# A change to a kernel

A Trainium2 kernel in raw Bass. Each change is traced through the code before it is run; then its result is given, and at the end why.

## The inputs

From the reference program:

~~~python
kernel_name = 'mk_seq_preln_d1_jaxref_r8_572a75'
~~~

The reference program's inputs, by name, type and shape:

~~~text
L0_attn_x: float32 [8, 1024, 128]
L0_attn_Wq: float32 [1024, 128]
L0_attn_Wk: float32 [1024, 128]
L0_attn_Wv: float32 [1024, 128]
L0_attn_Wg: float32 [8, 128]
L0_attn_bg: float32 [8]
L0_attn_Wdl: float32 [96, 128]
L0_attn_Lparam: float32 [8, 12]
L0_attn_Wo: float32 [128, 1024]
L0_attn_ln_g: float32 [128]
L0_attn_ln_b: float32 [128]
L0_ffn_Wg: float32 [128, 8]
L0_ffn_bg: float32 [8]
L0_ffn_We: float32 [8, 128, 128]
L0_ffn_be: float32 [8, 128]
~~~

## The kernel

This version passes the check below. Parts that the changes do not touch are left out, as marked.

~~~python
from contextlib import ExitStack
import numpy as np
import concourse.bass as bass
from concourse import mybir
P = 128
B, T, D = 8, 1024, 128
H = 8
LV = 12
E = 8
NC = T // P
NH = B * H
NLV = 11
LOW = 8
HIGH = NLV - LOW
# ... lines 15 to 36 left out
for _j in range(NC):
    for _lo in (0, T // 2):
        _a = max(_j * P, _lo)
        if _a < _lo + T // 2:
            GROUPS.append((_j, _a, _lo + T // 2))
NG = len(GROUPS)
UNITS = [[(0, 0, 8)], [(1, 1, 7)], [(2, 2, 6)], [(4, 4, 4), (5, 5, 3)], [(3, 3, 5)]]
NU = len(UNITS)
CONST = {}
_at = 0
for _name, _n in (("ma0", NTA * P), ("ma1", NTA * P), ("mb1", NTB * P), ("mb2", NTB * P), ("mb4", NTB * P),
                  ("m9", P), ("m10", P), ("ident", P), ("tri", P), ("suf", P), ("first", E), ("off", TA)):
# ... lines 49 to 51 left out
NMASK = CONST["ident"][0]
NCST = NCONST
def constants():
# ... lines 55 to 79 left out
    put("m9", np.broadcast_to(l_b[:, 0] == 9, (KB, P)))
    put("m10", np.broadcast_to(l_b[:, 0] == 10, (KB, P)))
    put("ident", row[None, :] == row[:, None])
    put("tri", row[:, None] <= row[None, :])
    put("suf", row[:, None] > row[None, :])
    out[:, CONST["first"][0]:CONST["first"][1]] = E - np.arange(E)
    return out
def program(nc, x, Wq, Wk, Wv, Wg, bg, Wdl, Lparam, Wo, ln_g, ln_b, fWg, fbg, fWe, fbe, masks, table, out):
    m_dram = nc.dram_tensor("m_scratch", [H, P, 2, P], F32, kind="Internal").ap()
    n_dram = nc.dram_tensor("n_scratch", [H // 2, P, 2, 2, P], F32, kind="Internal").ap()
    ea_dram = nc.dram_tensor("ea_scratch", [B, H * LOW, 2, T], F16, kind="Internal").ap()
    eb_dram = nc.dram_tensor("eb_scratch", [B, H * HIGH, 2, T], F16, kind="Internal").ap()
    with ExitStack() as outer:
        def sb(name, shape, dt=F32):
# ... lines 94 to 100 stand in the diff
        fwg2 = sb("fwg2", [P, 2 * E], F32R)
        wcat_hi = sb("wcat_hi", [P, NLOG], F32R)
        wcat_lo = sb("wcat_lo", [P, NLOG], F32R)
        def c(name, rows_=P):
            return cst[0:rows_, CONST[name][0] - NMASK:CONST[name][1] - NMASK]
# ... lines 106 to 112 stand in the diff
NA = LAG + 1
Q_U, NV = 2, 4
FULL = [g for g, (_j, _a, _b) in enumerate(GROUPS) if _b - _a == P]
SPLIT = [g for g in range(NG) if g not in FULL]
FULL_KEYS = [GROUPS[g][0] for g in FULL]
SLOTS = H * NG
HALF = T // 2
HC = NC // 2
NA_ROWS = LOW * H
NE_ROWS = NLV * H
HALF_B = TB // 2
LAST_XB = (5, 13)
NGATE = 18
CHAIN_TILE = 6
# ... lines 127 to 132 left out
PE_MORE = {10: [('Y', 0)], 24: [('Y', 1)], 74: [('T', 0)], 88: [('Z', 0)], 104: [('T', 1)], 122: [('X', 0)],
# ... lines 134 to 136 left out
           318: [('H', 12), ('H', 11)], 326: [('H', 13)], 353: [('H', 14)], 369: [('H', 15)]}
DVE_MORE = {13: [('t_stat', 2), ('t_stat', 1), ('t_stat', 0)], 20: [('t_stat', 3)], 21: [('o', 1)],
            32: [('stat1', 1)], 40: [('stat1', 2), ('stat1', 0)], 48: [('stat1', 3)], 77: [('t_low', 0)],
            92: [('z', 0), ('stat2', 0), ('stat2', 1)], 96: [('stat2', 2)], 97: [('stat2', 3)], 124: [('t_low', 1)],
            132: [('x_low', 0)], 137: [('x_low', 1)], 140: [('z', 1), ('gate', 0)], 152: [('gate', 1)],
            172: [('gate', 2)], 180: [('gate', 3)], 181: [('up', 0)], 189: [('softplus', 0)],
            192: [('softplus', 1), ('guard', 0)], 201: [('sums', 0)], 208: [('log', 0)], 209: [('log', 1)],
            212: [('up', 1)], 221: [('decay', 0)], 225: [('l_low', 0), ('up', 2)], 236: [('up', 3)],
            244: [('l_low', 1)], 245: [('up', 4)], 260: [('up', 5)], 276: [('up', 6)], 277: [('up', 7)],
            296: [('up', 8)], 309: [('up', 9)], 320: [('up', 10), ('up', 11)], 324: [('up', 12)], 332: [('up', 13)],
            352: [('up', 14)], 376: [('up', 15)], 383: [('o', 0)]}
ACT_MORE = {6: [('y', 0)], 24: [('y', 1)], 46: [('t_apply', 3)], 49: [('t_apply', 1)], 52: [('t_apply', 2)],
            69: [('t_apply', 0)], 74: [('t_high', 0)], 112: [('apply2', 0)], 118: [('t_high', 1)],
            121: [('apply2', 2)], 122: [('x_high', 0)], 126: [('x_high', 1)], 140: [('abs', 0), ('num', 0)],
# ... lines 151 to 158 stand in the diff
              "EL": (DVE_MORE, "l_low"), "X": (DVE_MORE, "x_low"), "L": (DVE_MORE, "gate"), "H": (DVE_MORE, "up")}
def slot_pieces(n, place):
    b, h = divmod(n, H)
    base = 4 * NG * n
    out = []
    if place in Q_AT and 0 < n < NH - 1:
        out.append((("q", n + 1, Q_AT[place]), base + [k for k in Q_OUT if Q_OUT[k] == Q_AT[place]][0]))
    if n % 2 and place in V_AT and n + 1 < NH:
        out.append((("v", (n + 1) // 2, V_AT[place]), base + [k for k in V_LOW if V_LOW[k] == V_AT[place]][0]))
    for kind, i in PE_MORE.get(4 * NG * h + place, ()):
        table, name = LAST_TAKER[kind]
        at = 4 * NG * H * b + [k for k in table if (name, i) in table[k]][0]
        if kind in TOKEN_PIECES and b + 1 < B:
            out.append(((kind, b + 1, i), at))
        if kind not in TOKEN_PIECES and b:
            out.append(((kind, b - 1, i), at))
    return out
FIRST_PIECES = [("C", 0, 0), ("R", 0, 0), ("T", 0, 0), ("T", 0, 1), ("Z", 0, 0), ("Z", 0, 1), ("G", 0, 0),
                ("EL", 0, 0), ("EL", 0, 1), ("q", 0, 0), ("q", 0, 1), ("v", 0, 0), ("v", 0, 1), ("v", 0, 2), ("v", 0, 3),
                ("q", 1, 0), ("q", 1, 1)]
LAST_PIECES = [("Y", B - 1, 0), ("Y", B - 1, 1), ("X", B - 1, 0), ("X", B - 1, 1), ("L", B - 1, 0)]
LAST_SIDE = ((3,), (2, 3))
LAST_CHAIN = 5
AUX_AT = {}
_count, _until = [0, 0], [-1000, -999]
_order = [(p, -99 + _i) for _i, p in enumerate(FIRST_PIECES)]
_order += [p for _n in range(NH) for _g in range(4 * NG) for p in slot_pieces(_n, _g)]
_order += [(p, 4 * NH * NG + _i) for _i, p in enumerate(LAST_PIECES)]
for _p, _at in _order:
    _k = 0 if _until[0] < _until[1] else 1
    AUX_AT[_p] = (len(AUX_AT), _k, _count[_k])
# ... lines 190 to 196 stand in the diff
            return ctx.enter_context(nc.sbuf_tensor(name, shape, dt))
        def pb(name, shape):
            return ctx.enter_context(nc.psum_tensor(name, shape, F32))
        def sem(name):
            return ctx.enter_context(nc.semaphore(name))
        xt_hi = [sb(f"xt_hi{k}", [P, T], F32R) for k in range(2)]
        xt_lo = [sb(f"xt_lo{k}", [P, T], F32R) for k in range(2)]
        mt = [sb(f"mt{k}", [P, 2, P], F32R) for k in range(2)]
        nt = sb("nt", [P, 2, 2, P], F32R)
        ra = [sb(f"ra{k}", [P, NTA, TA, NC], F16) for k in range(2)]
        rb = [sb(f"rb{k}", [KB, NTB, TB, NC], F16) for k in range(2)]
        q_hi = [sb(f"q_hi{k}", [P, T], F32R) for k in range(2)]
        q_lo = [sb(f"q_lo{k}", [P, T], F32R) for k in range(2)]
        v_all = sb("v_all", [P, 2, 3, NC, P], F32R)
# ... lines 211 to 234 left out
        late = sb("late", [P, 2, T])
        x2t = sb("x2t", [P, 2, T], F32R)
# ... lines 237 to 240 left out
        yt = late[:, 0, :]
# ... lines 242 to 253 left out
        wcr = first_use(W1 + 4 * WD, P, NLOG)
        row1 = first_use(W1 + 4 * WD + P, NLOG + 2 * P + E, 1)
        m_two, n_two = (two[:, :, :].rearrange("p a n -> p (a n)").rearrange("p (h k n) -> p h k n", h=H, k=2)
                        for two in (late, x2t))
        o_ps = pb("o_ps", [P, T])
        s_ps = pb("s_ps", [P, 2, 512])
        l_ps = pb("l_ps", [P, 2, 512])
        aux = pb("aux", [P, 2, 512])
        pm = pn = o_ps
        l2_ps = o_ps[:, :].rearrange("p (f c) -> p f c", f=2)
        last_banks = [s_ps[:, 0, :], s_ps[:, 1, :], l_ps[:, 0, :], l_ps[:, 1, :], o_ps[:, 0:512], o_ps[:, 512:], aux[:, 0, :],
                      aux[:, 1, :]]
        NB = len(last_banks)
        side = [w_all[:, k * T:(k + 1) * T].rearrange("p (i c) -> p i c", c=P) for k in range(3)]
        pt = s_ps[:, :, :].rearrange("p a n -> p (a n)")
        mask_in, n_in = sem("mask_in"), sem("n_in")
        s_qk, s_vo, s_we, s_cst, s_ones = (sem(n) for n in ("s_qk", "s_vo", "s_we", "s_cst", "s_ones"))
        s_lw, s_row, s_exp = sem("s_lw"), sem("s_row"), sem("s_exp")
        s_consts, s_m, s_wot, s_wotc, s_n, s_wet = (sem(n) for n in ("s_consts", "s_m", "s_wot", "s_wotc", "s_n", "s_wet"))
        s_hi, s_lo, s_mst, s_nst = (sem(n) for n in ("s_hi", "s_lo", "s_mst", "s_nst"))
        s_cat, s_rows, s_fwg, s_wes, s_wetc = (sem(n) for n in ("s_cat", "s_rows", "s_fwg", "s_wes", "s_wetc"))
        ra_in, rb_in, m_in = ([sem(f"{n}{k}") for k in range(2)] for n in ("ra_in", "rb_in", "m_in"))
# ... lines 276 to 282 stand in the diff
        e = {k: sem(f"e_{k}") for k in ("x_in xb st1 mv1 ve1 rs1 r0 r1 x1 st2 mv2 ve2 rs2 ms2 sh2 x20 x21 hi gate gexp gates "
                                        "chain total last h_full h_act h_chain side").split()}
        out_done = [sem(f"out_done{f}") for f in range(2)]
        RA_IN, RB_IN, EL = TA * 16, TB * 16, 4 * 16
        lng = rows[:, NLOG:NLOG + P]
        lnb = rows[:, NLOG + P:NLOG + 2 * P]
        fb = rows[:, NLOG + 2 * P:NLOG + 2 * P + E]
        halves = [slice(f * HC, (f + 1) * HC) for f in range(2)]
        def bank(piece):
            return aux[:, AUX_AT[piece][1], :]
        def freed(piece):
            return aux_free[AUX_AT[piece][1]]
        def wait_full(eng, piece):
            eng.wait_ge(aux_full, AUX_AT[piece][0] + 1)
        def wait_taken(eng, piece):
            eng.wait_ge(freed(piece), AUX_AT[piece][2] + 1)
        def part_of(n, g):
            return n * len(SPLIT) + SPLIT.index(g) + 1
        def v_ring(p):
            r0, r1 = (2 * p) % 3, (2 * p + 1) % 3
            return (slice(r0, r0 + 2), False) if r1 > r0 else (slice(0, 3, 2), True)
        def tiles_of(part):
            return slice(0, NC) if part is None else halves[part]
# ... lines 306 to 317 left out
        def store_el_part(eng, b, part):
            src = (elt_hi, elt_lo)[part]
            eng.dma_start(ea_dram[b, :, part], src[0:NA_ROWS, :]).then_inc(t["stored"], 16)
            eng.dma_start(eb_dram[b, :, part], src[NA_ROWS:NE_ROWS, :]).then_inc(t["stored"], 16)
        def load_ra(eng, n, qs):
            b, h = divmod(n, H)
            for q in qs:
                eng.dma_start(ra[n % 2][q * 2 * LOW:(q + 1) * 2 * LOW, :, q, :],
                              ea_dram[b, h * LOW:(h + 1) * LOW, :, q * T // TA:(q + 1) * T // TA]
                              .rearrange("l r (t i) -> (l r) t i", i=NC)).then_inc(ra_in[n % 2], 16)
        def load_rb(eng, n, qs):
            b, h = divmod(n, H)
            for q in qs:
                eng.dma_start(rb[n % 2][q * 2 * HIGH:(q + 1) * 2 * HIGH, :, q, :],
                              eb_dram[b, h * HIGH:(h + 1) * HIGH, :, q * T // TB:(q + 1) * T // TB]
# ... lines 333 to 336 left out
        def mean_var(dve, b, part, stats, mv, ve, s_st, s_mv, s_ve):
            tiles = tiles_of(part)
            base = b * MEAN_VAR + (MEAN_VAR if part else 0)
# ... lines 340 to 344 left out
            dve.wait_ge(s_mv, base + 3)
# ... lines 346 to 349 left out
            dve.wait_ge(s_mv, base + MEAN_VAR)
            dve.tensor_tensor(ve[:, tiles], mv[:, 4, tiles], mv[:, 5, tiles], ALU.add).then_inc(s_ve, parts(part))
        def pool_mean_var(pool, b, stats, mv, ve, s_st, s_mv, s_ve):
            base = b * MEAN_VAR
# ... lines 354 to 356 left out
            pool.wait_ge(s_mv, base + 2)
            pool.tensor_scalar(mv[:, 0, :], mv[:, 1, :], -0.5, None, ALU.mult).then_inc(s_mv, 1)
            pool.tensor_scalar(mv[:, 5, :], mv[:, 3, :], 1.0 / D, EPS, ALU.mult, ALU.add).then_inc(s_mv, 1)
            pool.wait_ge(s_mv, base + 4)
            pool.tensor_tensor(mv[:, 2, :], stats[:, :, 1], mv[:, 0, :], ALU.add).then_inc(s_mv, 1)
            pool.wait_ge(s_mv, base + 5)
            pool.tensor_tensor(mv[:, 4, :], mv[:, 2, :], mv[:, 2, :], ALU.mult).then_inc(s_mv, 1)
            pool.wait_ge(s_mv, base + MEAN_VAR)
# ... lines 365 to 374 left out
        with nc.Block() as block:
            @block.sync
            def _(sp):
                def load_x(b):
                    if b:
                        sp.wait_ge(t["stored"], EL * b)
                    sp.dma_start(tx[:, :, :], x[b].rearrange("(i t) c -> t i c", i=NC)).then_inc(t["x_in"], 16)
# ... lines 382 to 387 left out
                def load_levels(n):
                    if n >= 2:
                        sp.wait_ge(l_mm, NU * (n - 1))
# ... lines 391 to 397 left out
                def first_m(n):
                    sp.dma_start(mt[n][:, :, :].bitcast(F32), m_two[:, n, :, :]).then_inc(m_in[n], 16)
# ... lines 400 to 402 left out
                def load_m(n):
                    wait_full(sp, ("q", n - 2, 1))
                    sp.dma_start(mt[n % 2][:, :, :].bitcast(F32), m_dram[n % H]).then_inc(m_in[n % 2], 16)
                def load_n(p):
# ... lines 407 to 409 left out
                    for i in range(2):
                        sp.dma_start(nt[:, :, i, :].bitcast(F32),
                                     n_dram[p % (H // 2), :, :, 1 - i if swap else i, :]).then_inc(n_in, 16)
# ... lines 413 to 415 left out
                def store_out(b, f):
                    sp.wait_ge(e["total"], 2 * b + f + 1)
                    sp.dma_start(out[b].rearrange("(i t) c -> t i c", i=NC)[:, halves[f]],
                                 yn[:, halves[f], :]).then_inc(out_done[f], 16)
                def store_weights(n):
                    if n == 0:
                        sp.dma_start(m_dram.rearrange("h c k n -> c h (k n)"),
                                     m_two[:, :, :, :].rearrange("c h k n -> c h (k n)")).then_inc(s_mst, 16)
                    else:
                        for part in range(2):
                            for i in range(2):
                                sp.dma_start(n_dram[:, :, part, i].rearrange("g c n -> c g n"),
                                             n_two[:, i::2, part, :].bitcast(F32)).then_inc(s_nst, 16)
                load_x(0)
                sp.dma_start(cst[:, :], table).then_inc(s_cst, 16)
# ... lines 431 to 435 left out
                sp.dma_start(mask[:, :], masks).then_inc(mask_in, 16)
                sp.wait_ge(s_hi, 1)
                sp.wait_ge(s_lo, 1)
                for n in range(2):
                    first_m(n)
                store_weights(0)
                for f in range(2):
                    wait_taken(sp, ("EL", 0, f))
                sp.wait_ge(t["el_lo"], 2)
                store_el_part(sp, 0, 1)
                sp.wait_ge(s_hi, 2)
                sp.wait_ge(s_lo, 2)
                first_n()
                sp.wait_ge(t["stored"], EL)
                sp.wait_ge(zeroed, 4)
# ... lines 451 to 463 stand in the diff
                    if h == 0:
                        if b >= 2:
                            store_out(b - 2, 1)
                        if b:
                            load_residual(b - 1)
                    if h == 5 and b + 2 < B:
                        load_x(b + 2)
                    if h == 5 and b == B - 1:
                        load_last_x()
                    if h == 6 and b:
                        store_out(b - 1, 0)
                    if n + 3 < NH:
                        load_m(n + 3)
                    if h == 4 and b + 1 < B:
# ... lines 478 to 490 left out
            def _(pool):
# ... lines 492 to 517 left out
                def scale_y(b, f):
                    pool.wait_ge(e["r0"], NC * b + (f + 1) * HC)
                    pool.tensor_tensor(yn[:, halves[f], :], yn[:, halves[f], :], over(lng, P, HC), ALU.mult).then_inc(e["r1"], 1)
                def add_x(b, f):
                    pool.wait_ge(e["r1"], 2 * b + f + 1)
                    pool.wait_ge(e["xb"], 2 * b + f + 1)
                    pool.tensor_tensor(yn[:, halves[f], :], yn[:, halves[f], :], yx[:, halves[f], :],
                                       ALU.add).then_inc(e["x1"], 1)
                def shifted_x(b, f):
                    src = tx if b == B - 1 else yx
                    pool.wait_ge(e["x_in"], 16 * (b + 1))
                    pool.tensor_tensor(src[:, halves[f], :], src[:, halves[f], :], over(lnb, P, HC),
                                       ALU.add).then_inc(e["xb"], 1)
                def total(b, f):
                    wait_taken(pool, ("H", b, (f + 1) * NC - 1))
# ... lines 533 to 538 stand in the diff
                        if k > 1:
                            pool.wait_ge(e["side"], 2 * f + 1)
                        pool.tensor_tensor(side[0][:, halves[f], :], side[0][:, halves[f], :], side[k][:, halves[f], :],
                                           ALU.add).then_inc(e["side"], 1)
                def last_total():
                    pool.wait_ge(e["h_chain"], LAST_CHAIN * HC)
                    pool.tensor_tensor(yn[:, halves[0], :], yn[:, halves[0], :], yx[:, halves[0], :], ALU.add).then_inc(e["x1"], 1)
                    pool.wait_ge(e["x1"], 2 * B + 1)
                    pool.wait_ge(e["side"], 2)
                    pool.tensor_tensor(yn[:, halves[0], :], yn[:, halves[0], :], side[0][:, halves[0], :],
                                       ALU.add).then_inc(e["total"], 1)
                def more(b, place):
                    for kind, i in POOL_MORE.get(place, ()):
                        if kind == "t_dev" and b + 1 < B:
                            pool_mean_var(pool, b + 1, t_st, t_mv, t_ve, t["st"], t["mv"], t["ve"])
                            token_deviation(b + 1)
                        if kind == "t_apply" and b + 1 < B:
                            token_apply(pool, b + 1, 2 * i)
                        if kind == "dev1" and b:
                            pool_mean_var(pool, b - 1, e_st1, e_mv1, e_ve1, e["st1"], e["mv1"], e["ve1"])
                            first_deviation(b - 1, None)
                        if kind == "apply1" and b:
                            first_apply(b - 1, 2 * i)
                        if kind == "scale" and b:
                            scale_y(b - 1, i)
                        if kind == "add" and b:
                            add_x(b - 1, i)
                        if kind == "apply2" and b:
                            second_apply(pool, b - 1, 2 * i)
                        if kind == "xb" and b:
                            shifted_x(b - 1, i)
# ... lines 570 to 575 stand in the diff
                pool.memset(minus, -1.0).then_inc(s_ones, 1)
                pool.memset(mhalf[:, :], -0.5).then_inc(ready, 1)
                for k in range(2):
                    pool.memset(rb[k][:, :, :, :], 0.0).then_inc(zeroed, 1)
                pool.wait_ge(s_cst, 16)
                for k in range(2):
                    pool.tensor_copy(ra[k][:, :, :, :], c("off")[:, None, :, None].broadcast_to([P, NTA, TA, NC])).then_inc(zeroed, 1)
                pool.wait_ge(ready, 2)
                token_deviation(0)
                for i0 in range(HC, NC, 2):
                    token_apply(pool, 0, i0)
                for n in range(NH):
                    b, h = divmod(n, H)
                    for place in range(4 * NG):
# ... lines 590 to 602 left out
            def _(act):
                def exps(n, u):
                    k = n % 2
                    b, h = divmod(n, H)
                    act.wait_ge(l_mm, n * NU + u + 1)
# ... lines 608 to 620 left out
                    last.then_inc(w_done, 1)
# ... lines 622 to 637 left out
                def token_high(b, f):
                    wait_full(act, ("T", b, f))
                    if b >= 2:
                        act.wait_ge(y_done, 2 * (b - 1))
                    act.activation(xt_hi[b % 2][:, f * HALF:(f + 1) * HALF], bank(("T", b, f)), ACT.Copy).then_inc(t["hi"], 1)
# ... lines 643 to 678 left out
                def high_x2(b, f):
                    wait_full(act, ("X", b, f))
                    act.activation(x2t_hi[:, f * HALF:(f + 1) * HALF], bank(("X", b, f)), ACT.Copy).then_inc(e["hi"], 1)
# ... lines 682 to 691 left out
                def more(b, place):
                    for kind, i in ACT_MORE.get(place, ()):
# ... lines 694 to 711 left out
                        if kind == "apply2" and b:
# ... lines 713 to 729 left out
                token_ln(0)
                act.wait_ge(s_wot, 1)
                act.activation(wot, pt, ACT.Copy).then_inc(s_wotc, 1)
                level_ln(0)
                for f in range(2):
                    level_high(0, f)
                act.wait_ge(t["el_hi"], 4)
                store_el_part(act, 0, 0)
                act.wait_ge(s_n, 1)
                act.activation(n_two[:, :, 0, :], per_head(pn[:, :]), ACT.Copy).then_inc(s_hi, 1)
                act.activation(mhalf_exp[:, :], mhalf[:, :], ACT.Exp).then_inc(s_exp, 1)
                act.wait_ge(t["stored"], EL)
                act.wait_ge(zeroed, 4)
                load_ra(act, 0, range(TA // 2, TA))
                load_rb(act, 0, range(HALF_B))
                act.wait_ge(s_cat, 4)
                act.wait_ge(s_fwg, 2)
                act.wait_ge(s_consts, 1)
                for u in range(NU):
                    exps(0, u)
                act.wait_ge(s_rows, 1)
                act.wait_ge(s_wetc, 2)
                for n in range(NH):
                    b, h = divmod(n, H)
                    for place in range(4 * NG):
                        g = place // 4
                        if place % 4 == 1 and g in SPLIT:
                            high_a(n, g)
                        if place % 4 == 2 and g in U_AT and n + 1 < NH:
                            exps(n + 1, U_AT[g])
                        if n % 2 and place in V_HIGH and n + 1 < NH:
                            high_v((n + 1) // 2, V_HIGH[place])
                        more(b, 4 * NG * h + place)
                for f in range(2):
                    take_y(B - 1, f)
# ... lines 765 to 776 left out
            def _(dve):
                def take_q(n, u):
                    piece = ("q", n, u)
                    cols = slice(u * HALF, (u + 1) * HALF)
                    wait_full(dve, piece)
                    dve.tensor_copy(q_hi[n % 2][:, cols], bank(piece)).then_inc(q_hi_done, 1)
                    dve.wait_ge(q_hi_done, Q_U * n + u + 1)
                    dve.tensor_tensor(q_lo[n % 2][:, cols], bank(piece), q_hi[n % 2][:, cols].bitcast(F32),
# ... lines 785 to 800 left out
                                        bank(piece)[:, 2 * P:4 * P].rearrange("p (e n) -> p e n", e=2)).then_inc(v_full_done, 1)
                    dve.tensor_copy(v_hi[:, r, 2 * u:2 * u + 2, :].rearrange("p e j n -> p j e n"),
                                    bank(piece).rearrange("p (j e n) -> p j e n", j=2, e=2)).then_inc(v_hi_done, 1)
                    low_v(0, u)
                def weigh(n, g):
                    j, t0, t1 = GROUPS[g]
                    at = W_AT[j] + t0 // P - j
                    if n == 0 and g == 0:
                        dve.wait_ge(s_n, 1)
                    if g == 0:
                        dve.wait_ge(w_done, (n + 1) * NU)
                    dve.wait_ge(s_mm, n * NG + g + 1)
                    dve.tensor_tensor(a[(n * NG + g) % NA][:, 0:t1 - t0], s_ps[:, g % 2, 0:t1 - t0],
                                      w[n % 2][:, at:at + (t1 - t0) // P, :].rearrange("p i n -> p (i n)"),
# ... lines 815 to 827 stand in the diff
                def token_statistics(b, i0):
                    dve.wait_ge(t["x_in"], 16 * (b + 1))
                    statistics(tx, t_st, i0, t["st"])
                def token_mean(b):
                    mean_var(dve, b, None, t_st, t_mv, t_ve, t["st"], t["mv"], t["ve"])
                def token_low(b, f):
                    piece = ("T", b, f)
                    cols = slice(f * HALF, (f + 1) * HALF)
                    dve.wait_ge(t["hi"], 2 * b + f + 1)
                    dve.tensor_tensor(xt_lo[b % 2][:, cols], bank(piece), xt_hi[b % 2][:, cols].bitcast(F32),
                                      ALU.subtract).then_inc(freed(piece), 1)
                def add_biases(b, f):
                    piece = ("Z", b, f)
                    wait_full(dve, piece)
                    dve.tensor_tensor(z[:, halves[f], :], bank(piece)[:, 0:HC * NLOG].rearrange("p (i n) -> p i n", i=HC),
                                      over(rows[:, 0:NLOG], NLOG, HC), ALU.add).then_inc(freed(piece), 1)
# ... lines 844 to 936 left out
                def low_x2(b, f):
                    piece = ("X", b, f)
                    cols = slice(f * HALF, (f + 1) * HALF)
                    dve.wait_ge(e["hi"], 2 * b + f + 1)
                    dve.tensor_tensor(x2t_lo[:, cols], bank(piece), x2t_hi[:, cols].bitcast(F32),
# ... lines 942 to 978 left out
                def add_up(b, hh):
# ... lines 980 to 982 left out
                    base = (b * NC + i) * CHAIN_TILE
# ... lines 984 to 986 left out
                    for acc, k, need in turns:
                        ex = 4 * f + k
                        last = k == turns[-1][1]
                        if need:
                            dve.wait_ge(e["chain"], base + need)
# ... lines 992 to 998 left out
                def more(b, place):
                    for kind, i in DVE_MORE.get(place, ()):
# ... lines 1001 to 1014 left out
                        if kind == "log" and b + 1 < B:
                            level_logs(b + 1, i)
                        if kind == "l_low" and b + 1 < B:
                            low_logs(b + 1, i)
                        if kind == "o" and (b or i == 0):
                            take_o(b - i, i)
                        if kind == "stat1" and b:
                            first_statistics(b - 1, 2 * i)
                        if kind == "stat2" and b:
                            second_statistics(b - 1, 2 * i)
                        if kind == "x_low" and b:
                            low_x2(b - 1, i)
                        if kind == "gate" and b:
                            gates(b - 1, i)
                        if kind == "up" and b:
# ... lines 1030 to 1036 stand in the diff
                wait_full(dve, ("C", 0, 0))
                pc = bank(("C", 0, 0))
                dve.tensor_copy(wcr_t[:, 0:LV * H].rearrange("p (l h) -> p l h", h=H),
                                pc[:, 0:LV * H].rearrange("p (h l) -> p l h", h=H)).then_inc(s_cat, 1)
                dve.tensor_copy(be_t, pc[:, NLOG:NLOG + E]).then_inc(s_cat, 1)
                dve.tensor_copy(wcr_t[:, LV * H:], pc[:, LV * H:NLOG]).then_inc(freed(("C", 0, 0)), 1)
                wait_taken(dve, ("C", 0, 0))
                dve.wait_ge(s_cat, 2)
                dve.tensor_copy(wcat_hi[:, :], wcr_t).then_inc(s_cat, 1)
                dve.wait_ge(s_cat, 3)
                dve.tensor_tensor(wcat_lo[:, :], wcr_t, wcat_hi[:, :].bitcast(F32), ALU.subtract).then_inc(s_cat, 1)
                wait_full(dve, ("R", 0, 0))
                pr = bank(("R", 0, 0))
                dve.tensor_copy(rows[:, 0:LV * H].rearrange("p (l h) -> p l h", h=H),
                                pr[:, 0:LV * H].rearrange("p (h l) -> p l h", h=H)).then_inc(s_rows, 1)
                dve.tensor_copy(rows[:, LV * H:], pr[:, LV * H:NLOG + 2 * P + E]).then_inc(freed(("R", 0, 0)), 1)
# ... lines 1053 to 1063 left out
                dve.wait_ge(s_m, 1)
# ... lines 1065 to 1090 left out
                dve.wait_ge(s_wet, 1)
# ... lines 1092 to 1134 left out
            def _(pe):
# ... lines 1136 to 1139 left out
                def unit(n, u):
# ... lines 1141 to 1145 left out
                    if n:
                        pe.wait_ge(w_done, n * NU + u)
                    elif u >= 2:
                        pe.wait_ge(w_done, u - 1)
                    elif u:
# ... lines 1151 to 1154 left out
                    def mm(f, o, lhsT, rhs):
                        r = pe.matmul(o, lhsT, rhs, start=not started[f], stop=True, skip_group_check=True)
# ... lines 1157 to 1173 left out
                                last = mm(f, l_bank[f], m("m9" if d == 3 else "m10", KB),
                                          rb[k][:, f * NTB // 2:(f + 1) * NTB // 2, :, i0:i0 + cnt].rearrange(
                                              "p t q i -> p (t q) i"))
                        slot += cnt
                    last.then_inc(l_mm, 1)
                def scores(n, g):
                    j, t0, t1 = GROUPS[g]
                    k, b = n % 2, n // H
                    if n == 0 and g == 0:
                        pe.wait_ge(s_wetc, 2)
                    if g < Q_U:
                        wait_taken(pe, ("q", n, g))
                    if n or g >= 2:
                        pe.wait_ge(a_done, n * NG + g - 1)
# ... lines 1188 to 1207 stand in the diff
                    o = o_ps[:, t0:t1]
                    if g in FULL:
                        pe.wait_ge(a_done, n * NG + g + 1)
                        last = pe.matmul(o, v_full[:, vr, FULL.index(g), :], a[r][:, 0:t1 - t0],
                                         start=False, stop=True, skip_group_check=True)
                    else:
# ... lines 1214 to 1220 stand in the diff
                    if AUX_AT[piece][2]:
                        pe.wait_ge(freed(piece), AUX_AT[piece][2])
                    return bank(piece)
                def query(n, u):
                    o = claim(("q", n, u))
                    xk = n // H % 2
                    cols = slice(u * HALF, (u + 1) * HALF)
                    if u == 0:
                        pe.wait_ge(m_in[n % 2], 16 * (n // 2 + 1))
                    if n % H == 0:
                        wait_taken(pe, ("T", n // H, u))
                    three(o, mt[n % 2][:, 0, :], mt[n % 2][:, 1, :], xt_hi[xk][:, cols],
                          xt_lo[xk][:, cols]).then_inc(aux_full, 1)
                def value(p, u):
# ... lines 1235 to 1239 left out
                    for jj in range(2):
                        keys = slice((2 * u + jj) * P, (2 * u + jj + 1) * P)
                        last = three(o[:, jj * 2 * P:(jj + 1) * 2 * P], xt_hi[xk][:, keys], xt_lo[xk][:, keys], n_hi, n_lo)
                    last.then_inc(aux_full, 1)
                def turn_y(b, f):
                    o = claim(("Y", b, f))
                    pe.wait_ge(y_done, 2 * b + f + 1)
                    for i in range(HC):
                        last = pe.transpose(o[:, i * P:(i + 1) * P], yt[:, (f * HC + i) * P:(f * HC + i + 1) * P], c("ident"))
                    last.then_inc(aux_full, 1)
                def turn_x(b, f):
                    o = claim(("T", b, f))
                    pe.wait_ge(t[f"xn{f}"], HC * (b + 1))
                    for i in range(HC):
                        last = pe.transpose(o[:, i * P:(i + 1) * P], tx[:, f * HC + i, :], c("ident"))
                    last.then_inc(aux_full, 1)
                def token_logits(b, f):
                    o = claim(("Z", b, f))
                    wait_taken(pe, ("T", b, f))
                    for i in range(HC):
                        tok = slice((f * HC + i) * P, (f * HC + i + 1) * P)
                        last = three(o[:, i * NLOG:(i + 1) * NLOG], xt_hi[b % 2][:, tok], xt_lo[b % 2][:, tok],
# ... lines 1262 to 1270 left out
                def turn_logs(b, f):
                    o = claim(("EL", b, f))
                    pe.wait_ge(t["ell"], 4 * b + 2 * (f + 1))
                    for i in range(HC):
                        last = pe.transpose(o[0:NE_ROWS, i * P:(i + 1) * P], z[:, f * HC + i, 0:NE_ROWS], c("ident"))
                    last.then_inc(aux_full, 1)
                def turn_x2(b, f):
                    o = claim(("X", b, f))
                    pe.wait_ge(e[f"x2{f}"], HC * (b + 1))
                    for i in range(HC):
                        last = pe.transpose(o[:, i * P:(i + 1) * P], yx[:, f * HC + i, :], c("ident"))
                    last.then_inc(aux_full, 1)
                def gate_logits(b):
# ... lines 1284 to 1286 left out
                    for i in range(NC):
                        if i % HC == 0:
                            wait_taken(pe, ("X", b, i // HC))
                        tok = slice(i * P, (i + 1) * P)
                        both = o[:, 2 * i * E:(2 * i + 2) * E]
                        pe.matmul(both, x2t_hi[:, tok], fwg2[:, :], start=True, stop=True, skip_group_check=True)
                        last = pe.matmul(both[:, 0:E], x2t_lo[:, tok], fwg2[:, 0:E], start=False, stop=True,
                                         skip_group_check=True)
                    last.then_inc(aux_full, 1)
                def experts(b, hh):
                    o = claim(("H", b, hh))
                    i, f = divmod(hh, 2)
                    tok = slice(i * P, (i + 1) * P)
                    cols = slice(f * HALF, (f + 1) * HALF)
                    if b == 0 and hh == 0:
                        pe.wait_ge(s_wetc, 2)
                    three(o, x2t_hi[:, tok], x2t_lo[:, tok], wet_hi[:, cols], wet_lo[:, cols]).then_inc(aux_full, 1)
                def last_experts(hh):
                    i, f = divmod(hh, 2)
                    if hh == 0:
                        pe.wait_ge(w_done, NH * NU)
# ... lines 1308 to 1313 left out
                    tok = slice(i * P, (i + 1) * P)
                    cols = slice(f * HALF, (f + 1) * HALF)
                    three(last_banks[hh % NB], x2t_hi[:, tok], x2t_lo[:, tok], wet_hi[:, cols],
                          wet_lo[:, cols]).then_inc(e["h_full"], 1)
                def piece(kind, n, i):
# ... lines 1319 to 1324 left out
                    if kind == "T":
# ... lines 1326 to 1338 left out
                def turn_level_weights():
                    o = claim(("C", 0, 0))
                    pe.transpose(o[:, 0:NLOG], wcr, c("ident")[0:NLOG, 0:NLOG])
                    pe.transpose(o[:, NLOG:NLOG + E], be8, c("ident")[0:E, 0:E]).then_inc(aux_full, 1)
                def spread_rows():
                    o = claim(("R", 0, 0))
                    fb_at = NLOG + 2 * P
                    pe.matmul(o[:, 0:fb_at + E], ones[0:1, :], row1, start=True, stop=True, skip_group_check=True)
                    pe.matmul(o[:, fb_at:fb_at + E], minus, fwg, start=False, stop=True,
                              skip_group_check=True).then_inc(aux_full, 1)
                def query_weights():
                    pe.wait_ge(s_qk, 32)
                    for h in range(H):
                        cols = slice(h * P, (h + 1) * P)
                        last = pe.matmul(pm[:, cols], wq[:, cols], wk[:, cols], start=True, stop=True)
                    last.then_inc(s_m, 1)
                def turn_out_weights():
                    pe.wait_ge(s_vo, 32)
                    for h in range(H):
                        cols = slice(h * P, (h + 1) * P)
                        last = pe.transpose(pt[:, cols], wo[:, cols], c("ident"))
                    last.then_inc(s_wot, 1)
                def value_weights():
                    pe.wait_ge(s_wotc, 1)
                    pe.wait_ge(s_lo, 1)
                    for h in range(H):
                        cols = slice(h * P, (h + 1) * P)
                        last = pe.matmul(pn[:, cols], wv[:, cols], wot[:, cols], start=True, stop=True)
                    last.then_inc(s_n, 1)
                def turn_expert_weights():
                    pe.wait_ge(s_wes, 3)
                    for k in range(E):
                        cols = slice(k * P, (k + 1) * P)
                        last = pe.transpose(pt[:, cols], we[:, cols], c("ident"))
                    last.then_inc(s_wet, 1)
                def keep_busy(o, count):
                    for _ in range(count):
                        pe.matmul(o, mask[:, 0:P], mask[:, 0:4 * P], start=True, stop=True, skip_group_check=True)
# ... lines 1377 to 1383 left out
                    turn_x(0, f)
                pe.wait_ge(s_cat, 4)
                for f in range(2):
                    token_logits(0, f)
                query_weights()
                turn_out_weights()
                pe.wait_ge(ready, 2)
                decay_sums(0)
                for f in range(2):
                    turn_logs(0, f)
                value_weights()
                for u in range(Q_U):
                    query(0, u)
                pe.wait_ge(mask_in, 16)
                keep_busy(s_ps[:, 1, :], 7)
                for u in range(2):
                    value(0, u)
                pe.wait_ge(s_consts, 1)
                for u in range(NU):
                    unit(0, u)
                    if u == 0:
                        turn_expert_weights()
                    if u < 2:
                        value(0, u + 2)
                    if u in (2, 3):
                        scores(0, u - 2)
                    if u == 3:
                        for k in range(Q_U):
                            query(1, k)
                wait_taken(pe, ("q", 1, 0))
                keep_busy(bank(("q", 1, 0)), 10)
                for n in range(NH):
                    for place in range(4 * NG):
                        g = place // 4
                        if place % 4 == 0 and (n or g >= 2):
# ... lines 1419 to 1439 left out
def kernel(**inputs):
# ... lines 1441 to 1453 left out
    args.append(nc.dram_tensor("out_0", [B, T, D], F32, kind="ExternalOutput").ap())
# ... lines 1455 to 1457 left out
~~~

## The check

Each version is built for the chip and then run in the instruction-level simulator with its race detector on. The run must end, and the outputs must be finite and agree with the reference within bounds. A version can fail by a data race, a semaphore race, a deadlock, NaN or inf, wrong values, a read of memory that it has not written, or a refusal by the build. The simulator fills memory that was never written with NaN and refuses most reads of bytes that still belong to an earlier tile. The race detector takes semaphore waits and drains, with what follows from them, as order. Queue order serves between TensorE's matmuls and transposes, except in the row-tile case below; on another engine it does not order a compute instruction's write after an earlier compute instruction's read, whatever the distance. It also counts as data races, when nothing orders them, two engines on one PSUM bank and 32-partition quadrant, reads included; two matmuls from different row tiles of one tiling mode into one bank and quadrant; and two Pool instructions in which different Q7 cores both read or both write the same 16 partitions, the cores being counted from each operand's start partition. A wait on an engine's compute instruction covers its earlier compute instructions. Most reads of SBUF or PSUM bytes last written under another tensor's name are refused, padding included.

## Change 1, to the kernel above

~~~diff
--- before.py
+++ after.py
@@ -94,7 +94,6 @@
             return outer.enter_context(nc.sbuf_tensor(name, shape, dt))
         cst = sb("cst", [P, NCST - NMASK])
         mask = sb("mask", [P, NMASK], F16)
-        identr = sb("identr", [P, P], F32R)
         rows = sb("rows", [P, NLOG + 2 * P + E])
         wet_hi = sb("wet_hi", [P, E * P], F32R)
         wet_lo = sb("wet_lo", [P, E * P], F32R)
@@ -106,7 +105,7 @@
         def m(name, rows_=P):
             return mask[0:rows_, CONST[name][0]:CONST[name][1]]
         main_stage(nc, x, Wq, Wk, Wv, Wg, bg, Wdl, Lparam, Wo, ln_g, ln_b, fWg, fbg, fWe, fbe, masks, table, out,
-                   m_dram, n_dram, ea_dram, eb_dram, cst, mask, m, c, identr, rows,
+                   m_dram, n_dram, ea_dram, eb_dram, cst, mask, m, c, rows,
                    wet_hi, wet_lo, fwg2, wcat_hi, wcat_lo)
 MEAN_VAR = 6
 LAG = 5
@@ -151,8 +150,8 @@
             145: [('exp', 0)], 170: [('ln', 0)], 189: [('lnl', 0)], 220: [('l_high', 0)], 240: [('l_high', 1)]}
 POOL_MORE = {25: [('t_dev', 0)], 32: [('xb', 0)], 36: [('dev1', 0)], 44: [('apply1', 1)], 45: [('apply1', 0)],
              52: [('apply1', 2)], 65: [('xb', 1), ('apply1', 3), ('scale', 0)], 69: [('scale', 1)], 77: [('add', 0)],
-             81: [('add', 1)], 89: [('dev2', 0)], 101: [('apply2', 1)], 113: [('apply2', 3)], 273: [('total', 0)],
-             369: [('total', 1)]}
+             81: [('add', 1)], 89: [('dev2', 0)], 101: [('apply2', 1)], 113: [('apply2', 3)], 273: [('total', 0)], 321: [('base', 0)],
+             369: [('total', 1)], 376: [('base', 1)]}
 TOKEN_PIECES = ("T", "Z", "G", "EL")
 AUX_KINDS = ("q", "v", "Y", "T", "Z", "X", "L", "G", "EL", "H")
 LAST_TAKER = {"Y": (ACT_MORE, "y"), "T": (DVE_MORE, "t_low"), "Z": (DVE_MORE, "z"), "G": (DVE_MORE, "sums"),
@@ -190,7 +189,7 @@
     _count[_k] += 1
     _until[_k] = _at
 def main_stage(nc, x, Wq, Wk, Wv, Wg, bg, Wdl, Lparam, Wo, ln_g, ln_b, fWg, fbg, fWe, fbe, masks, table, out,
-               m_dram, n_dram, ea_dram, eb_dram, cst, mask, m, c, identr, rows,
+               m_dram, n_dram, ea_dram, eb_dram, cst, mask, m, c, rows,
                wet_hi, wet_lo, fwg2, wcat_hi, wcat_lo):
     with ExitStack() as ctx:
         def sb(name, shape, dt=F32):
@@ -276,7 +275,7 @@
         l_mm, w_done, zeroed = sem("l_mm"), sem("w_done"), sem("zeroed")
         s_mm, a_done, a_hi_done, a_lo_done = sem("s_mm"), sem("a_done"), sem("a_hi_done"), sem("a_lo_done")
         q_hi_done, v_hi_done, v_full_done = sem("q_hi_done"), sem("v_hi_done"), sem("v_full_done")
-        o_done, y_done, ready = sem("o_done"), sem("y_done"), sem("ready")
+        o_done, y_done, y_base, ready = sem("o_done"), sem("y_done"), sem("y_base"), sem("ready")
         aux_full, aux_free = sem("aux_full"), [sem(f"aux_free{k}") for k in range(2)]
         t = {k: sem(f"t_{k}") for k in ("x_in st mv ve rs sh xn0 xn1 hi abs exp ln lam g lamc sums run bias lnl ell el_hi "
                                         "el_lo stored").split()}
@@ -451,13 +450,13 @@
                 load_ra(sp, 0, range(TA // 2))
                 load_rb(sp, 0, range(HALF_B, TB))
                 load_ra(sp, 1, range(TA))
+                load_x(1)
                 store_weights(1)
                 sp.wait_ge(s_mst, 16)
                 load_rb(sp, 1, range(TB))
                 load_m(2)
                 sp.wait_ge(s_nst, 64)
                 load_n(1)
-                load_x(1)
                 load_levels(2)
                 for n in range(NH):
                     b, h = divmod(n, H)
@@ -533,6 +532,18 @@
                     pool.wait_ge(e["chain"], CHAIN_TILE * (b * NC + (f + 1) * HC))
                     pool.tensor_tensor(yn[:, halves[f], :], yn[:, halves[f], :], yx[:, halves[f], :],
                                        ALU.add).then_inc(e["total"], 1)
+                def base(b, f):
+                    if b == 0 and f == 0:
+                        for k in range(2):
+                            pool.wait_ge(m_in[k], 16)
+                        pool.wait_ge(s_mst, 16)
+                        pool.wait_ge(s_nst, 64)
+                    if b:
+                        pool.wait_ge(e["total"], 2 * (b - 1) + f + 1)
+                    wait_taken(pool, ("T", b, f))
+                    cols = slice(f * HALF, (f + 1) * HALF)
+                    pool.tensor_tensor(yt[:, cols], xt_hi[b % 2][:, cols].bitcast(F32), xt_lo[b % 2][:, cols].bitcast(F32),
+                                       ALU.add).then_inc(y_base, 1)
                 def last_sides(f):
                     pool.wait_ge(e["h_act"], NC * (f + 1))
                     for k in range(1, 3):
@@ -570,6 +581,8 @@
                         if kind == "dev2" and b:
                             pool_mean_var(pool, b - 1, e_st2, e_mv2, e_ve2, e["st2"], e["mv2"], e["ve2"])
                             second_deviation(b - 1, None)
+                        if kind == "base":
+                            base(b, i)
                         if kind == "total" and b:
                             total(b - 1, i)
                 pool.memset(ones, 1.0).then_inc(s_ones, 1)
@@ -815,13 +828,9 @@
                                       ALU.mult).then_inc(a_done, 1)
                 def take_o(b, f):
                     dve.wait_ge(o_done, 2 * b + f + 1)
-                    if b == 0 and f == 0:
-                        dve.wait_ge(s_mst, 16)
-                        dve.wait_ge(s_nst, 64)
-                    if b:
-                        dve.wait_ge(e["total"], 2 * (b - 1) + f + 1)
+                    dve.wait_ge(y_base, 2 * b + f + 1)
                     cols = slice(f * HALF, (f + 1) * HALF)
-                    dve.tensor_tensor(yt[:, cols], o_ps[:, cols], xt_hi[b % 2][:, cols].bitcast(F32), ALU.add).then_inc(y_done, 1)
+                    dve.tensor_tensor(yt[:, cols], o_ps[:, cols], yt[:, cols], ALU.add).then_inc(y_done, 1)
                 def statistics(src, stats, i0, s_st):
                     for i in range(i0, i0 + 2):
                         dve.bn_stats(stats[:, i, :], src[:, i, :]).then_inc(s_st, 1)
@@ -1030,7 +1039,6 @@
                             add_up(b - 1, i)
                 dve.memset(onesq[:, :], 1.0).then_inc(ready, 1)
                 dve.wait_ge(s_cst, 16)
-                dve.tensor_copy(identr[:, :], c("ident")).then_inc(s_consts, 1)
                 for i0 in range(0, NC, 2):
                     token_statistics(0, i0)
                 token_mean(0)
@@ -1188,20 +1196,15 @@
                     keys = slice(j * P, (j + 1) * P)
                     three(s_ps[:, g % 2, 0:t1 - t0], xt_hi[b % 2][:, keys], xt_lo[b % 2][:, keys],
                           q_hi[k][:, t0:t1], q_lo[k][:, t0:t1]).then_inc(s_mm, 1)
-                def residual(b, f):
-                    if b:
-                        pe.wait_ge(y_done, 2 * (b - 1) + f + 1)
-                    else:
-                        pe.wait_ge(w_done, NU)
-                    o = o_ps[:, f * HALF:(f + 1) * HALF]
-                    pe.matmul(o, identr[:, :], xt_lo[b % 2][:, f * HALF:(f + 1) * HALF], start=True, stop=True,
-                              skip_group_check=True)
                 def values(n, g):
                     j, t0, t1 = GROUPS[g]
                     b, h = divmod(n, H)
                     r, vr = (n * NG + g) % NA, n % 3
-                    if h == 0 and g < 2:
-                        residual(b, g)
+                    fresh = h == 0 and g < 2
+                    if fresh and b:
+                        pe.wait_ge(y_done, 2 * (b - 1) + g + 1)
+                    elif fresh:
+                        pe.wait_ge(w_done, NU)
                     if n % 2 == 0 and g == 0:
                         for u in range(NV):
                             wait_taken(pe, ("v", n // 2, u))
@@ -1214,7 +1217,8 @@
                         pe.wait_ge(a_lo_done, part_of(n, g))
                         for lhs, rhs in ((v_hi, a_hi), (v_hi, a_lo), (v_lo, a_hi)):
                             last = pe.matmul(o, lhs[:, vr, j, :], rhs[r][:, 0:t1 - t0],
-                                             start=False, stop=True, skip_group_check=True)
+                                             start=fresh, stop=True, skip_group_check=True)
+                            fresh = False
                     if h == H - 1 and g in FULL:
                         last.then_inc(o_done, 1)
                 def claim(piece):
~~~

### Trace

1. Hunks in order.
   - `identr` [P, P] F32R is dropped from SBUF, from the `main_stage` call and from its signature.
   - `POOL_MORE` gains `321: [('base', 0)]` and `376: [('base', 1)]`.
   - Semaphore `y_base` is added.
   - `load_x(1)` on SP moves ahead of `store_weights(1)`.
   - Pool gains `base(b, f)`, which writes `yt` (`late[:, 0, :]`) from `xt_hi` and `xt_lo`, and gains its dispatch.
   - `take_o` on DVE waits on `y_base`, reads `yt` in place of `xt_hi`, and loses its own waits on `s_mst`, `s_nst` and `e["total"]`.
   - The DVE copy into `identr`, with its `.then_inc(s_consts, 1)`, is removed.
   - PE `residual` is removed; its waits move into `values`, and the first split matmul takes `start=fresh`.

2. Geometry. `GROUPS` has j = 0 as (0,0,512), (0,512,1024), then more; the low half gives 4 groups and the high half 8, so NG = 12 and 4·NG = 48. A batch has 8·48 = 384 places. Place 321 is h = 6, place 33; 376 is h = 7, place 40.

3. Does the new `start=fresh` leave stale sums? `fresh` holds for h == 0 and g < 2. Both groups are 512 wide, hence in SPLIT, and each covers one whole 2 KiB bank of `o_ps`. The first of three matmuls has start=True and writes all 512 columns; `fresh = False` then lets the other two add. The Trainium skill's PSUM page says that a first matmul clears the bits of its whole bank in the quadrants it writes, and no other group is open in that bank then. The arithmetic closes.

4. Are the waits of `residual` kept? For b = 0 it had `pe.wait_ge(w_done, NU)`; `values` has the same under `elif fresh`. For b = 3, g = 1 it waits `y_done` ≥ 2·2+1+1 = 6, which is `take_o(2, 1)`, as before. Closed by those lines.

5. Values. Before, PE put `xt_lo` into the bank and DVE added `xt_hi`. Now Pool forms hi + lo and DVE adds `o_ps`. The sum is the same up to rounding. Pool reads only SBUF; DVE has one PSUM and one SBUF input, which is legal.

6. Counter `y_base`. Pool runs base(0,0), base(0,1), base(1,0), and so on to base(7,1), giving 1, 2, 3, ... 16. `take_o(b, f)` waits 2b+f+1, the matching value at the first, middle (b = 3, f = 1: 8) and last (16) trips. Only Pool increments it.

7. Is the first write of `yt` safe against the weights in `late`? `m_two` views `late`, read by `first_m` and `store_weights(0)`. `base(0, 0)` waits `m_in[0]` and `m_in[1]` ≥ 16 and `s_mst` ≥ 16. Could a later load fill `m_in[0]`'s 16? `load_m(2)` first does `wait_full(sp, ("q", 0, 1))`, and query(0,0) itself waits `m_in[0]` ≥ 16, so the first load has landed before. `load_m(3)` is held by ("q",1,1) in the same way. The question closes on `wait_full(sp, ("q", n - 2, 1))`.

8. Later writes of `yt`. `base(b, f)` keeps `pool.wait_ge(e["total"], 2 * (b - 1) + f + 1)`, the condition `take_o` had. Pool's total(b-1, 0) is at 273, before 321, and total(b-1, 1) at 369, before 376, so Pool does not wait on its own later work. What else views `late` in lines 237 to 253 is left out.

9. Reads of `xt_hi`, `xt_lo`. `wait_taken(pool, ("T", b, f))` is met by `token_low`'s increment, and `token_low` waits `t["hi"]`, so both halves are written. Reuse two batches later: `token_high(b)` waits `y_done` ≥ 2(b-1), the end of take_o(b-2, 1), which waits base(b-2, 1). `token_low` follows through `t["hi"]`. This closes.

10. In-place `take_o`: PE's `turn_y` waits `y_done`, after the DVE write. The wait on `y_base` orders the Pool write before the DVE read. Nothing circular appears: take_o(b, 0) at DVE 383 needs Pool 321, whose total needs only chain steps of batch b-1, placed by DVE 376.

11. `load_x(1)` moved: it waits `t["stored"]` ≥ EL, and SP has already waited `t["stored"]` ≥ EL before `load_ra(sp, 0, ...)`. It adds no stall on that wait; `t["x_in"]` still reaches 32 from the second load. That it now precedes `store_weights(1)` touches `tx` only.

12. The removed DVE line carried an increment. The old line was `dve.tensor_copy(identr[:, :], c("ident")).then_inc(s_consts, 1)`. Does anything still wait on `s_consts`? ACT has `act.wait_ge(s_consts, 1)` before `for u in range(NU): exps(0, u)`. PE has `pe.wait_ge(s_consts, 1)` before `unit(0, u)`. Neither is in a hunk, so both stay.

13. Who else raises `s_consts`? The printed increments on DVE go to `s_cat`, `s_rows`, `ready` and the freed semaphores; on Pool to `s_ones`, `ready`, `zeroed`; the printed DMAs to `s_cst`, `mask_in`, `s_mst` and others. None goes to `s_consts`. Lines 1053 to 1063 and 1065 to 1134 are left out, so another increment there cannot be excluded by sight. The threshold is against it: both waits ask for 1, and the identr copy stood near the start of DVE's program and supplied that 1. A second increment would never have been what these waits asked for.

14. Following the count: `s_consts` stays 0. PE has done `value(0, 0)` and `value(0, 1)`, then halts at its wait before unit(0, 0), so `l_mm` remains 0. ACT halts at its own wait and would in any case wait for `l_mm` ≥ 1. DVE's `weigh(0, 0)` needs `w_done` ≥ NU = 5 and never passes. Pool and SP then stop on work that follows. The run does not end.

15. Weighing. The dataflow of `base`, `take_o` and the fresh start closes on the printed lines. The certain fault, on every schedule, is the orphaned `s_consts` wait on PE and ACT, met in the prologue before any `base` runs. The reservation is a possible increment in left-out DVE lines. The forecast is a hang at `pe.wait_ge(s_consts, 1)` and `act.wait_ge(s_consts, 1)`.

Verdict before the run: it deadlocks (chance of passing: 14 in 100).

### Result

The version deadlocked.

~~~text
DeadlockException: Deadlock detected!
simulate(): machine quiescent with 20 timeline(s) still parked — deadlock:
  core 0 I-123: parked on SemWait { wait: SyncWait { sync_type: semaphore, id: 146, ant_name: Some("aux_free0"), wait_mode: sem_ge_imm, wait_value: Some(8), wait_reg: None }, receive_overhead_ns: 0 }
  core 0 I-13567: parked on SemWait { wait: SyncWait { sync_type: semaphore, id: 110, ant_name: Some("s_consts"), wait_mode: sem_ge_imm, wait_value: Some(1), wait_reg: None }, receive_overhead_ns: 12 }
  core 0 I-2083: parked on SemWait { wait: SyncWait { sync_type: semaphore, id: 136, ant_name: Some("a_hi_done"), wait_mode: sem_ge_imm, wait_value: Some(1), wait_reg: None }, receive_overhead_ns: 35 }
  core 0 I-4084: parked on SemWait { wait: SyncWait { sync_type: semaphore, id: 110, ant_name: Some("s_consts"), wait_mode: sem_ge_imm, wait_value: Some(1), wait_reg: None }, receive_overhead_ns: 4 }
[cut]
~~~

## Trying a fix

Steps 12 to 14 found it: I-13567 and I-4084 are parked on `s_consts` at 1; the message is cut. No `identr` remains to guard, and `s_cat` ≥ 4, already awaited by both engines, covers the earlier DVE constants. Both printed waits should go; no substitute increment is needed.

~~~diff
--- before.py
+++ after.py
@@ -758,5 +758,4 @@
                 act.wait_ge(s_cat, 4)
                 act.wait_ge(s_fwg, 2)
-                act.wait_ge(s_consts, 1)
                 for u in range(NU):
                     exps(0, u)
@@ -1403,5 +1402,4 @@
                 for u in range(2):
                     value(0, u)
-                pe.wait_ge(s_consts, 1)
                 for u in range(NU):
                     unit(0, u)
~~~

Without the orphaned waits, PE reaches `unit(0, 0)` and ACT reaches `exps(0, 0)`. The order lost is small: the fourth `s_cat` increment comes after the old copy's place on DVE and after its `s_cst` wait. A wait on `s_consts` in a left-out line would still hang. The hang also hid `base`, whose alias and semaphore order may fail where `late` has unprinted views. Steps 3 to 10 hold, so a pass is likely. Chance of passing: 84 in 100.

The patched version passed the check.

The pass confirms that both waits could go and that no remaining wait on `s_consts` blocks the run; `base` and the fresh start passed with them, though no run tested those hunks alone (the patched version was not run on a chip). The patch cures the fault and gives up no part of the change. The name `s_consts` in the semaphore list is left without a printed use and could go too.

## Why change 1 failed

The rule is that a wait for a count that no increment reaches never ends; it follows from the code and the message. Before the change, the `identr` copy on DVE raised the semaphore once, just after `dve.wait_ge(s_cst, 16)`. A chip would hang too: the Trainium skill's page on debugging hangs lists unsatisfiable semaphore waits as a cause of hangs (not run on a chip).

The trace in hindsight. The forecast was right, and by the real cause. Step 12 decided it by asking who still waits on the removed increment; step 14 followed the count.

Step 13 is false in its lists: "The printed increments on DVE go to `s_cat`, `s_rows`, `ready` and the freed semaphores". Printed DVE lines also raise `q_hi_done`, `v_full_done`, `v_hi_done`, `a_done`, `y_done`, `s_st` in `statistics` and `s_ve` in `mean_var`. Likewise "on Pool to `s_ones`, `ready`, `zeroed`" omits `s_mv` in `pool_mean_var`, `e["r1"]`, `e["x1"]`, `e["xb"]`, `e["side"]`, `e["total"]` and `y_base`. None is `s_consts`, so its conclusion stands.

Step 13 also calls lines 1065 to 1134 left out, though line 1091, `dve.wait_ge(s_wet, 1)`, is printed. Its argument from the threshold excludes nothing, since a wait for 1 also passes at a higher count. It guessed about left-out DVE lines; the message settles that no increment reached `s_consts` before the run stopped, and the patched version passes once the two waits are gone.

To carry over. When a change deletes an instruction that carries a semaphore increment, search every engine for waits on that semaphore and check that the increments that remain still reach each threshold, or that the waits went too.
